# A change to a kernel

A Trainium2 kernel in raw Bass. Each change is traced through the code before it is run; then its result is given, and at the end why.

## The inputs

From the reference program:

~~~python
kernel_name = 'mk_recurrent_d2_jaxref_r8_dbd1b8'
~~~

The reference program's inputs, by name, type and shape:

~~~text
L0_attn_hidden_states: float32 [8, 256, 256]
L0_attn_wq: float32 [256, 256]
L0_attn_bq: float32 [256]
L0_attn_wk: float32 [256, 256]
L0_attn_bk: float32 [256]
L0_attn_wv: float32 [256, 256]
L0_attn_bv: float32 [256]
L0_attn_wo: float32 [256, 256]
L0_attn_bo: float32 [256]
L0_ffn_Wr: float32 [8, 256]
L0_ffn_Wg: float32 [8, 176, 256]
L0_ffn_Wu: float32 [8, 176, 256]
L0_ffn_Wd: float32 [8, 256, 176]
L0_ffn_Wsg: float32 [352, 256]
L0_ffn_Wsu: float32 [352, 256]
L0_ffn_Wsd: float32 [256, 352]
L1_attn_Wq: float32 [2048, 256]
L1_attn_Wk: float32 [2048, 256]
L1_attn_Wv: float32 [2048, 256]
L1_attn_Wg: float32 [2048, 256]
L1_attn_Wo: float32 [256, 2048]
L1_attn_Ws1: float32 [16, 256]
L1_attn_Ws2: float32 [1024, 16]
L1_attn_bs2: float32 [1024]
L1_attn_g_norm_weight: float32 [128]
L1_ffn_rg_w: float32 [16, 256]
L1_ffn_ru_w: float32 [16, 256]
L1_ffn_extra_scale: float32 [16]
L1_ffn_extra_bias: float32 [16]
L1_ffn_Wg: float32 [16, 176, 256]
L1_ffn_Wu: float32 [16, 176, 256]
L1_ffn_Wd: float32 [16, 256, 176]
L1_ffn_Sg: float32 [352, 256]
L1_ffn_Su: float32 [352, 256]
L1_ffn_Sd: float32 [256, 352]
~~~

## The kernel

This version passes the check below. Parts that the changes do not touch are left out, as marked.

~~~python
from contextlib import ExitStack
import numpy as np
import concourse.bass as bass
from concourse import mybir
F32 = mybir.dt.float32
BF16 = mybir.dt.bfloat16
F32R = mybir.dt.float32r
ALU = mybir.AluOpType
ACT = mybir.ActivationFunctionType
AX = mybir.AxisListType
P = 128
BATCH, SEQ, D = 8, 256, 256
TOK = BATCH * SEQ
KC = D // P
TILES = TOK // P
CH = 512
TURNS = TOK // CH
CT = CH // P
ST = SEQ // P
EPS = 1e-5
NEG = -1.0e30
NH0, HD0 = 32, 8
HPQ = 4
PAIRS = NH0 // 2
SLOTS = 2 * PAIRS
# ... lines 26 to 31 stand in the diff
HW = KC * (DK + DK + 2 * DK)
HALF = DK // 2
R1 = 16
SCALE1 = DK ** -0.5
CLAMP = 32.0
PAIR1 = NH1 // 2
RG = 32
RS = 3 * RG
GUW = 2 * F0
EW = KC * GUW + 2 * D
FS_CHUNKS = -(-FS0 // P)
SW = 2 * KC * FS0 + FS_CHUNKS * D
NB0 = TOK * K0 // P + E0 - 1
NB1 = TOK * K1 // P + E1 - 1
BEHIND = 6
LATE = TILES - BEHIND + 1
assert F0 == F1 and FS0 == FS1
RINGX, RINGY, RINGS = 4, 3, 4
RINGT = 4
HCOLS = FS_CHUNKS * P
W0SH = 0
W0Q = W0SH + SW
W0F = W0Q + 4 * KC * D
W1O = NH1 * HW
WCOLS = W1O + NH1 * D
W0V = W1O
W0S = W0F
assert W0V + HPQ * CT * D <= WCOLS and W0F + E0 * EW <= (NH1 - 2) * HW and E1 * EW <= WCOLS
def w1_head(h):
    return (NH1 - 1 - h) * HW
class Count:
    def __init__(self, sem, per, base=0):
        self.sem, self.per, self.base = sem, per, base
    def at(self, turn, n):
        return turn * self.per + (self.base + n)
def build(nc, A, out, phases=3):
    with ExitStack() as ctx:
        def sb(name, shape, dt=F32):
            return ctx.enter_context(nc.sbuf_tensor(name, shape, dt))
        def sem(name):
            return ctx.enter_context(nc.semaphore(name))
        def count(name, per):
            return Count(sem(name), per)
        ps = ctx.enter_context(nc.psum_tensor("ps", [P, 8, 512], F32))
        x_res = sb("x_res", [P, TILES, D])
        weights = sb("weights", [P, WCOLS])
# ... lines 78 to 81 left out
        block_row, first_row = sb("block_row", [P, NB1]), sb("first_row", [P, E1])
        cols = sb("cols", [P, 16])
        bqs = sb("bqs", [P, KC])
        router0 = sb("router0", [P, KC, E0])
        lower0 = sb("lower0", [P, E0 * E0])
# ... lines 87 to 93 left out
        causal = weights[:, W0S + NH1 * M:W0S + NH1 * M + P]
# ... lines 95 to 98 left out
        LEFT = (nc.sbuf_bytes_remaining // 4) - 8
# ... lines 100 to 102 left out
        work = sb("work", [P, LEFT])
        S_AT = LEFT - KC * TOK
        room = {"attention": S_AT, "blocks": S_AT, "stay": S_AT, "slots": S_AT, "experts": S_AT, "route1": LEFT}
        used = {"attention": 0, "blocks": 0, "stay": 0, "slots": SPLIT1, "experts": 0, "route1": S_AT}
# ... lines 107 to 125 left out
        f0_loaded = sem("f0_loaded")
# ... lines 127 to 205 left out
        used["blocks"] = BLOCKS_AT
        NORM0_WORDS = KC * CH + CT * 10
        xb = carve("blocks", RINGX, D)
        yb = carve("blocks", RINGY, D)
        xbT = carve("blocks", 2, 2 * D)
        out_thb = carve("blocks", 2, D)
        h_pad = carve("blocks", 2, HCOLS)
        hbT = carve("blocks", 2, HCOLS)
        th_b = carve("blocks", 2, FS0)
        used["stay"] = max(used["attention"] + NORM0_WORDS, used["blocks"])
# ... lines 216 to 219 left out
        S = work[:, S_AT:LEFT].rearrange("p (c d) -> p c d", c=TILES)
        v0 = weights[:, W0V:W0V + HPQ * CT * D].rearrange("p (j c d) -> p j c d", j=HPQ, c=CT)
        bias_wide = oT0[:, :, 0:P]
        xn_late, xT_late = S[:, 2:2 + TILES - LATE, :], S[:, 8:10, :]
# ... lines 224 to 229 left out
        scores_done = count("scores_done", HEADS2)
# ... lines 231 to 237 left out
        s0_done, s0_ready = count("s0_done", 2), count("s0_ready", 2)
        lg0_done, lg0_copied = count("logits0_done", 1), count("logits0_copied", 1)
        bias_done0, bias_ready0 = sem("out_bias_done"), sem("out_bias_ready")
        xg_zeroed, s_zeroed = sem("xg_zeroed"), sem("s_zeroed")
        class Route:
            def __init__(self, name, experts, top, blocks, words, lower, loop, keep, before=None):
                self.E, self.top, self.NB, self.words, self.lower = experts, top, blocks, words, lower
# ... lines 245 to 260 left out
                used[loop] = max(used[loop], at + blocks * E)
                self.cube = work[:, at:at + blocks * E].rearrange("p (b e) -> p b e", e=E)
# ... lines 263 to 265 left out
                self.blocks, self.start, self.end = carve(loop, E), carve(loop, E), carve(loop, E)
                self.owner = carve(loop, blocks)
                self.coef = carve(keep, top, TILES)
                self.index = carve(keep, top, TILES, dt=mybir.dt.int32)
                self.expert = carve(keep, blocks, dt=mybir.dt.int32)
# ... lines 271 to 350 left out
            def dve_counts(self, dve):
                self.step(dve, dve.tensor_scalar(self.count, self.pos[:, TILES, :], 1.0 / P, (P - 1) / (2.0 * P),
                                                 ALU.mult, ALU.add))
                self.step(dve, dve.tensor_scalar(self.end, self.count, 8388608.0, None, ALU.add))
                self.step(dve, dve.tensor_scalar(self.blocks, self.end, 8388608.0, None, ALU.subtract))
            def dve_starts(self, dve):
                E = self.E
                cube = self.hot[:, 0:E, :]
                low = self.lower[:, :].rearrange("p (e f) -> p e f", e=E)
                self.step(dve, dve.tensor_tensor(cube, low, self.blocks.unsqueeze(1).broadcast_to([P, E, E]), ALU.mult))
                self.step(dve, dve.tensor_reduce(self.start, cube, AX.X, ALU.add))
                self.step(dve, dve.tensor_tensor(self.end, self.start, self.blocks, ALU.add))
            def dve_ranks(self, dve):
                rank = self.pos[:, 0:TILES, :]
                self.step(dve, dve.scalar_tensor_tensor(rank, self.start.unsqueeze(1).broadcast_to([P, TILES, self.E]), float(P),
                                                        rank, ALU.mult, ALU.add))
            def dve_place(self, dve, k):
                rank = self.pos[:, 0:TILES, :]
                self.step(dve, dve.tensor_tensor(self.hot, self.sel[:, k, :, :], rank, ALU.mult))
                self.step(dve, dve.tensor_reduce(self.at[:, k, :], self.hot, AX.X, ALU.add))
            def dve_index(self, dve):
                dve.tensor_copy(self.index, self.at).then_inc(self.slots_ready.sem, 1)
            def dve_slots_of(self, dve, bank):
                self.dve_take_ranks(dve, bank)
                self.dve_counts(dve)
                self.dve_starts(dve)
                self.dve_ranks(dve)
                for k in range(self.top):
                    self.dve_place(dve, k)
                self.dve_index(dve)
            def dve_owners(self, dve):
                E, NB = self.E, self.NB
                cube = self.cube
                dve.wait_ge(self.slots_ready.sem, self.slots_ready.at(0, 1))
                self.step(dve, dve.tensor_tensor(cube, block_row[:, 0:NB].unsqueeze(2).broadcast_to([P, NB, E]),
                                                 self.end.unsqueeze(1).broadcast_to([P, NB, E]), ALU.is_ge))
                self.step(dve, dve.tensor_reduce(self.owner, cube, AX.X, ALU.add))
                dve.tensor_scalar(self.expert, self.owner, float(E - 1), float(self.words), ALU.min, ALU.mult)\
                   .then_inc(self.blocks_ready.sem, 1)
            def pool_scatter(self, pool, rows, c, k, src, done=None):
                pool.indirect_dma_start(out=rows, out_offset=bass.IndirectOffsetOnAxis(ap=self.index[:, k, c:c + 1], axis=0),
                                        in_=src, in_offset=None).then_inc(done or self.scattered.sem, 16)
            def at_all(self):
                return 16 * TILES * self.top
        route0 = Route("layer0", E0, K0, NB0, EW, lower0, "stay", "stay")
        xg0 = nc.dram_tensor("xg0", (NB0 * P, D), F32, kind="Internal").ap()
        yg0 = nc.dram_tensor("yg0", (NB0 * P, D), F32, kind="Internal").ap()
# ... lines 398 to 404 stand in the diff
        xb_loaded = [sem(f"xb_loaded{n}") for n in range(RINGX)]
        y_stored = [sem(f"y_stored{n}") for n in range(RINGY)]
        yk_loaded = [sem(f"yk_loaded{n}") for n in range(2)]
        h_cleared = sem("h_cleared")
        z_step, z_ready, out_th_ready, z_gated, z_mixed, x1_ready = (
            sem(n) for n in ("z_step", "z_ready", "out_th_ready", "z_gated", "z_mixed", "x1_ready"))
        ln_stats, ln_mean, ln_rstd = (carve("stay", *n) for n in ((2, 6), (TILES, 2), (TILES, 2)))
        ln_step, ln_ready, ln_pow, xn1_ready = sem("ln_step"), sem("ln_ready"), sem("ln_pow"), sem("xn1_ready")
        lg1_done, lg1_copied, lg1_gated = sem("lg1_done"), sem("lg1_copied"), sem("lg1_gated")
        def w0(which, kc, a, b):
            at = W0Q + (which * KC + kc) * D
            return weights[:, at + a:at + b]
        def pair_of(s):
            w = s % PAIRS
            return s // PAIRS, w // (PAIRS // 2), (w % (PAIRS // 2)) // 2, (2 * (w % 2), 2 * (w % 2) + 1)
        def head_of(n):
            bb, mt, j, rows = pair_of(n // 2)
            return mt * (NH0 // KC) + rows[n % 2] * HPQ + j
        def pe_queries_keys(pe, t, mt):
            xT = norm0.xT
            if mt == 0:
                pe.wait_ge(norm0.xT_ready.sem, norm0.xT_ready.at(t, KC))
            for which, bank, done in ((0, 2 + mt, q_done), (1, 4 + mt, k_done)):
                for kc in range(KC):
                    last = pe.matmul(ps[:, bank, :], w0(which, kc, mt * P, (mt + 1) * P), xT[:, kc, :],
                                     start=kc == 0, stop=kc == KC - 1)
                last.then_inc(done.sem, 1)
        def pe_attention0(pe, t):
            xT = norm0.xT
            rows7 = ps[:, 7, :]
            def values(half):
                for c in range(2 * half, 2 * half + 2):
                    for kc in range(KC):
                        last = pe.matmul(ps[:, 6 + half, (c % 2) * D:(c % 2 + 1) * D], xT[:, kc, c * P:(c + 1) * P],
                                         w0(2, kc, 0, D), start=kc == 0, stop=kc == KC - 1)
                last.then_inc(v_done.sem, 1)
            def logits(turn):
                for c in range(CT):
                    for kc in range(KC):
                        last = pe.matmul(rows7[:, c * E0:(c + 1) * E0], xT[:, kc, c * P:(c + 1) * P], router0[:, kc, :],
                                         start=kc == 0, stop=kc == KC - 1)
                last.then_inc(lg0_done.sem, 1)
            def bias_row():
                pe.wait_ge(bias_ready0, 1)
                for kc in range(KC):
                    last = pe.matmul(rows7[:, D:2 * D], bias_wide[:, kc, :], w0(3, kc, 0, D), start=kc == 0, stop=kc == KC - 1)
                last.then_inc(bias_done0, 1)
            def beside(s):
# ... lines 453 to 464 left out
                if t == TURNS - 2 and s == 22:
                    pe.wait_ge(o_copied.sem, o_copied.at(t, 1))
                    route0.pe_rank(pe, 6)
                if t < TURNS - 1:
# ... lines 469 to 481 left out
            def scores(s):
                bb, mt, j, rows = pair_of(s)
# ... lines 484 to 491 left out
                heads = [(2 * (s % 2) + hh, qT[32 * r:32 * r + 32, mt, :], kTm[32 * r:32 * r + 32, j, mt, :])
                         for hh, r in enumerate(rows)]
# ... lines 494 to 498 left out
                for bank, q, k in heads:
                    pe.matmul(ps[:, bank, P:BLK], ident_b[:, :], causal_b[:, :], start=False, stop=True,
                              skip_group_check=True).then_inc(scores_done.sem, 1)
# ... lines 502 to 511 left out
            def pv(s):
# ... lines 513 to 515 left out
                if s == PAIRS:
                    if t == 0:
                        pe.wait_ge(bias_ready0, 2)
                    if t < TURNS - 1:
# ... lines 520 to 540 left out
            def project(bb):
                pe.wait_ge(o_ready.sem, o_ready.at(t, bb + 1))
                if t == TURNS - 2 and bb == 0:
# ... lines 544 to 560 left out
            if t < TURNS - 1:
# ... lines 562 to 564 left out
            if t < TURNS - 1:
# ... lines 566 to 568 left out
        def act_attention0(act, t):
# ... lines 570 to 579 left out
            def logits(turn):
                act.wait_ge(lg0_done.sem, lg0_done.at(turn, 1))
                act.copy(route0.logits[:, turn * CT:(turn + 1) * CT, :].rearrange("p c e -> p (c e)"), ps[:, 7, 0:CT * E0])\
# ... lines 583 to 590 left out
            for s in range(SLOTS + LAG):
# ... lines 592 to 609 left out
                if t < TURNS - 1:
# ... lines 611 to 616 left out
                if t == TURNS - 2 and s == 15:
# ... lines 618 to 621 left out
            if t < TURNS - 1:
                queries(t + 1, 0)
                queries(t + 1, 1)
        def dve_attention0(dve, t):
# ... lines 626 to 648 left out
            def keep_out(bb):
                at = t * CT + ST * bb
                dve.wait_ge(s0_done.sem, s0_done.at(t, bb + 1))
                dve.tensor_tensor(S[:, at:at + ST, :], ps[:, 6 + bb, :].rearrange("p (c d) -> p c d", c=ST),
                                  out_bias[:, :].unsqueeze(1).broadcast_to([P, ST, D]), ALU.add).then_inc(s0_ready.sem, 1)
            def x_next(c, n):
                return x_res[:, (t + 1) * CT + c:(t + 1) * CT + c + n, :]
            def beside(s):
                if t == 0 and s == 13:
                    dve.wait_ge(bias_done0, 1)
                    dve.tensor_tensor(out_bias[:, :], ps[:, 7, D:2 * D], out_bias[:, :], ALU.add).then_inc(bias_ready0, 1)
                if t < TURNS - 1:
                    if s == 1:
                        norm0.dve_stats(dve, t + 1, x_next)
                    if s == 3:
                        norm0.dve_scale(dve, t + 1, x_next)
                if t == TURNS - 2:
                    if s == 13:
                        dve.wait_ge(lg0_copied.sem, lg0_copied.at(t + 1, 1))
                        route0.dve_shift(dve, route0.logits, route0.left)
                    if s == 16:
                        route0.dve_softmax(dve)
                    if s == 17:
                        route0.dve_select(dve, 0)
                    if s == 19:
                        route0.dve_select(dve, 1)
                    if s == 20:
                        route0.dve_mask(dve)
                    if s == 24:
                        route0.dve_slots_of(dve, 6)
                    if s == 27:
                        route0.dve_owners(dve)
            if t == 0:
                keys(0, 0)
                keys(0, 1)
            for s in range(SLOTS + LAG):
                if s < SLOTS:
                    b = 2 * (s % 2)
                    sc = ps[:, b:b + 2, :]
                    dve.wait_ge(scores_done.sem, scores_done.at(t, 2 * s + 2))
                    dve.tensor_reduce(nmax[:, s % RING, 0, :], sc[:, :, SEQ:BLK], AX.X, ALU.max, negate=True)\
                       .then_inc(max_ready.sem, 1)
                    dve.tensor_reduce(nmax[:, s % RING, 1, :], sc[:, :, 0:SEQ], AX.X, ALU.max, negate=True)\
                       .then_inc(max_ready.sem, 1)
                if s >= LAG:
                    copy_probs(s - LAG)
                beside(s)
                if s == PAIRS + LAG:
                    inverse(0)
                if s == SLOTS:
                    inverse(1)
            normalise(0)
# ... lines 701 to 709 stand in the diff
        def pe_blocks0(pe):
            offset = {}
            def expert_of(b):
                if b == 0:
                    pe.wait_ge(route0.blocks_ready.sem, route0.blocks_ready.at(0, 1))
                offset[b] = pe.value_load(route0.expert[0:1, b:b + 1], min_val=0, max_val=(E0 - 1) * EW)
            def turn_x(n):
                m = n - NB0 - BEHIND
                if n < NB0:
                    pe.wait_ge(xb_loaded[n % RINGX], 16 * (n // RINGX + 1))
                if n >= 2:
                    pe.wait_ge(x_copied, n - 1)
                if m >= 2:
                    pe.wait_ge(lg1_copied, m - 1)
                if n < UNITS:
                    src = xb[:, n % RINGX, :] if n < NB0 else XN[:, n - NB0, :]
                    for kc in range(KC):
                        last = pe.transpose(ps[:, n % 2, kc * P:(kc + 1) * P], src[:, kc * P:(kc + 1) * P], ident[:, :])
                if m >= 0:
                    pe.wait_ge(xn1_ready, m + 1)
                    for kc in range(KC):
                        last = pe.transpose(ps[:, n % 2, D + kc * P:D + (kc + 1) * P], XN[:, m, kc * P:(kc + 1) * P], ident[:, :])
                last.then_inc(x_turned, 1)
            def logits1(n):
                if n < NB0 + BEHIND:
                    return
                pe.wait_ge(x_copied, n + 1)
                for kc in range(KC):
                    last = pe.matmul(ps[:, n % 2, 0:2 * E1], xbT[:, n % 2, D + kc * P:D + (kc + 1) * P], router1[:, kc, :],
                                     start=kc == 0, stop=kc == KC - 1)
                last.then_inc(lg1_done, 1)
            def gate_up(b):
                pe.wait_ge(x_copied, b + 1)
                if b >= 2:
                    pe.wait_ge(h_ready, b - 1)
                for kc in range(KC):
                    last = pe.matmul(ps[:, 2 + b % 2, 0:GUW], xbT[:, b % 2, kc * P:(kc + 1) * P],
                                     experts0[:, bass.ds(offset[b] + kc * GUW, GUW)], start=kc == 0, stop=kc == KC - 1)
                last.then_inc(gu_done, 1)
            def turn_h(n, chunks):
                pe.wait_ge(h_ready, n + 1)
                if n >= 2:
                    pe.wait_ge(hT_copied, n - 1)
                for f in range(chunks):
                    last = pe.transpose(ps[:, 4 + n % 2, f * P:(f + 1) * P], h_pad[:, n % 2, f * P:(f + 1) * P], ident[:, :])
                last.then_inc(h_turned, 1)
            def down(b):
# ... lines 757 to 760 left out
                pe.matmul(ps[:, 6 + b % 2, 0:D], hbT[:, b % 2, 0:P], experts0[:, bass.ds(offset[b] + at, D)],
                          start=True, stop=False)
                pe.matmul(ps[:, 6 + b % 2, 0:D], hbT[:, b % 2, P:2 * P], experts0[:, bass.ds(offset[b] + (at + D), D)],
                          start=False, stop=True).then_inc(y_done, 1)
            def shared_gate_up(n):
                pe.wait_ge(x_copied, n + 1)
                pe.wait_ge(h_ready, n)
                for which in range(2):
                    for kc in range(KC):
                        at = (2 * kc + which) * FS0
                        last = pe.matmul(ps[:, 2 + which, 0:FS0], xbT[:, n % 2, kc * P:(kc + 1) * P], shared0[:, at:at + FS0],
                                         start=kc == 0, stop=kc == KC - 1)
                last.then_inc(gu_done, 1)
            def shared_down(n):
                pe.wait_ge(hT_copied, n + 1)
                pe.wait_ge(y_copied, n - 1)
                for f in range(FS_CHUNKS):
                    at = 2 * KC * FS0 + f * D
                    last = pe.matmul(ps[:, 6 + n % 2, 0:D], hbT[:, n % 2, f * P:(f + 1) * P], shared0[:, at:at + D],
# ... lines 780 to 906 left out
        def dve_blocks0(dve):
            def hidden(n, width):
# ... lines 909 to 912 left out
                if n == 0:
                    dve.wait_ge(h_cleared, 1)
# ... lines 915 to 1006 left out
        def pool_blocks0(pool):
            def mix(c):
                pool.wait_ge(z_gated, c + 1)
                z = zb[:, c % RINGY, :]
                pool.tensor_tensor(z, z, S[:, c, :], ALU.mult).then_inc(z_mixed, 1)
# ... lines 1012 to 1027 left out
            pool.wait_ge(s0_ready.sem, s0_ready.at(TURNS - 1, 2))
# ... lines 1029 to 1070 left out
        route1 = Route("layer1", E1, K1, NB1, EW, lower1, "route1", "keep1", route0)
        xg1 = nc.dram_tensor("xg1", (NB1 * P, D), F32, kind="Internal").ap()
        yg1 = nc.dram_tensor("yg1", (NB1 * P, D), F32, kind="Internal").ap()
# ... lines 1074 to 1096 left out
        def w1(h, at, n):
            at += w1_head(h % NH1)
            return weights[:, at:at + n]
# ... lines 1100 to 1108 left out
        def pe_slots(pe, t, part, beside=False):
# ... lines 1110 to 1167 left out
            def scores1(pp):
# ... lines 1169 to 1172 left out
                for keys, queries, at in ((slice(0, P), slice(0, SEQ), slice(0, SEQ)),
                                          (slice(P, SEQ), slice(P, SEQ), slice(SEQ, BLK))):
                    for half in range(2):
                        for hh in range(2):
                            rows = slice(HALF * hh, HALF * hh + HALF)
                            last = pe.matmul(ps[:, 4 + hh, at], k[rows, half, keys], q[rows, half, queries],
# ... lines 1179 to 1209 left out
            def project(pp):
# ... lines 1211 to 1214 left out
                for hh in range(2):
                    h = 2 * pp + hh
                    for c in range(ST):
                        last = pe.matmul(ps[:, 7, c * D:(c + 1) * D], ogT[:, hh, c * P:(c + 1) * P],
                                         weights[:, W1O + h * D:W1O + (h + 1) * D], start=h == 0 and c == 0,
# ... lines 1220 to 1288 left out
        def act_slots(act, t, part, beside=False):
# ... lines 1290 to 1384 left out
            act.copy(S[:, bass.ds(t * ST, ST), :], ps[:, 7, :].rearrange("p (c d) -> p c d", c=ST)).then_inc(s1_kept.sem, 1)
        def dve_slots(dve, t, x_next, part, beside=None):
# ... lines 1387 to 1406 left out
            def lower_s1(turn, bank=0):
                dve.wait_ge(s1_upper.sem, s1_upper.at(turn, 1))
                rows = slice(2 * RG, RS)
                dve.tensor_tensor(s1_split[rows, :], ps[rows, bank, 0:SEQ], s1_split[rows, :], ALU.subtract).then_inc(s1_ready.sem, 1)
# ... lines 1411 to 1551 left out
                pool.wait_ge(rms_step.sem, rms_step.at(t, 2 * pp + 2))
                pool.tensor_tensor(comb.rearrange(four), rstd1.rearrange(four), rs.rearrange(four), ALU.mult)\
                    .then_inc(comb_ready.sem, 1)
            for pp in (0,) if part == "first" else range(1, PAIR1 + 1):
                further, ahead, now, behind = steps(pp, part)
                if pp == LAST - 2 and part == "middle":
                    norm1.pool_all(pool, t + 1)
                if behind:
                    rms(pp - 1)
                if ahead:
                    lower_es(pp + 1)
                    rotate(2 * pp + 2)
                if now:
                    pool.wait_ge(okp_ready.sem, okp_ready.at(t, pp + 1))
                    pool.tensor_tensor(qe, okp.rearrange("p c h m -> p c (h m)"), enz[:, pp % 2, :, :], ALU.mult)\
                        .then_inc(qe_ready.sem, 1)
                if ahead:
                    rotate_end(2 * pp + 2)
                    rotate(2 * pp + 3)
                    rotate_end(2 * pp + 3)
                if further:
                    lower_vg(pp + 2)
                if beside is not None:
                    beside(pp)
        x4 = carve("experts", RINGX, D)
        xb4T = carve("experts", 2, D)
        y4 = carve("experts", RINGY, D)
        h4 = carve("experts", 2, HCOLS)
        h4T = carve("experts", 2, HCOLS)
        th4 = carve("experts", 2, FS1)
        out_th4 = carve("experts", 2, D)
        yk4 = carve("experts", 2, K1, D)
        z4 = carve("experts", RINGY, D)
        assert used["experts"] <= S_AT - 256 - SW
        shared1 = work[:, S_AT - 256 - SW:S_AT - 256]
        experts1 = weights[:, 0:E1 * EW]
        UNITS1 = NB1 + TILES
        F1_PARTS = PAIR1 + (E1 * EW - W1O + 2 * D - 1) // (2 * D)
        def again(sem, done):
            return Count(sem, 0, done)
        x4_turned, x4_copied = again(x_turned, UNITS + BEHIND), again(x_copied, UNITS + BEHIND)
        gu4_done, th4_ready, half4_step, h4_ready, h4_turned, h4T_copied, y4_done, y4_copied = (
            again(n, UNITS) for n in (gu_done, th_ready, half_step, h_ready, h_turned, hT_copied, y_done, y_copied))
        x4_loaded = [again(xb_loaded[n], 16 * len(range(n, NB0, RINGX))) for n in range(RINGX)]
        y4_stored = [again(y_stored[n], 16 * len(range(n, NB0, RINGY))) for n in range(RINGY)]
# ... lines 1597 to 1603 stand in the diff
                offset[b] = pe.value_load(route1.expert[0:1, b:b + 1], min_val=0, max_val=(E1 - 1) * EW)
            def turn_x(n):
                pe.wait_ge(x4_loaded[n % RINGX].sem, x4_loaded[n % RINGX].at(0, 16 * (n // RINGX + 1)))
                if n >= 2:
                    pe.wait_ge(x4_copied.sem, x4_copied.at(0, n - 1))
                for kc in range(KC):
                    last = pe.transpose(ps[:, n % 2, kc * P:(kc + 1) * P], x4[:, n % RINGX, kc * P:(kc + 1) * P], ident[:, :])
                last.then_inc(x4_turned.sem, 1)
            def gate_up(b):
                pe.wait_ge(x4_copied.sem, x4_copied.at(0, b + 1))
                if b >= 2:
                    pe.wait_ge(h4_ready.sem, h4_ready.at(0, b - 1))
                for kc in range(KC):
                    last = pe.matmul(ps[:, 2 + b % 2, 0:GUW], xb4T[:, b % 2, kc * P:(kc + 1) * P],
                                     experts1[:, bass.ds(offset[b] + kc * GUW, GUW)], start=kc == 0, stop=kc == KC - 1)
                last.then_inc(gu4_done.sem, 1)
            def turn_h(n, chunks):
                pe.wait_ge(h4_ready.sem, h4_ready.at(0, n + 1))
                if n >= 2:
                    pe.wait_ge(h4T_copied.sem, h4T_copied.at(0, n - 1))
                for f in range(chunks):
                    last = pe.transpose(ps[:, 4 + n % 2, f * P:(f + 1) * P], h4[:, n % 2, f * P:(f + 1) * P], ident[:, :])
                last.then_inc(h4_turned.sem, 1)
            def down(b):
                pe.wait_ge(h4T_copied.sem, h4T_copied.at(0, b + 1))
                if b >= 2:
                    pe.wait_ge(y4_copied.sem, y4_copied.at(0, b - 1))
                at = KC * GUW
                pe.matmul(ps[:, 6 + b % 2, 0:D], h4T[:, b % 2, 0:P], experts1[:, bass.ds(offset[b] + at, D)],
                          start=True, stop=False)
                pe.matmul(ps[:, 6 + b % 2, 0:D], h4T[:, b % 2, P:2 * P], experts1[:, bass.ds(offset[b] + (at + D), D)],
                          start=False, stop=True).then_inc(y4_done.sem, 1)
            def shared_gate_up(n):
                pe.wait_ge(x4_copied.sem, x4_copied.at(0, n + 1))
                pe.wait_ge(h4_ready.sem, h4_ready.at(0, n))
                for which in range(2):
                    for kc in range(KC):
                        at = (2 * kc + which) * FS1
                        last = pe.matmul(ps[:, 2 + which, 0:FS1], xb4T[:, n % 2, kc * P:(kc + 1) * P], shared1[:, at:at + FS1],
                                         start=kc == 0, stop=kc == KC - 1)
                last.then_inc(gu4_done.sem, 1)
            def shared_down(n):
                pe.wait_ge(h4T_copied.sem, h4T_copied.at(0, n + 1))
                pe.wait_ge(y4_copied.sem, y4_copied.at(0, n - 1))
                for f in range(FS_CHUNKS):
# ... lines 1649 to 1657 left out
            for b in range(NB1):
                if b + 1 < NB1:
# ... lines 1660 to 1668 left out
            down(NB1 - 2)
            turn_h(NB1 - 1, 2)
            pe.wait_ge(sh1_loaded.sem, sh1_loaded.at(0, 16))
            for c in range(TILES):
                n = NB1 + c
# ... lines 1674 to 1676 left out
                if c == 0:
                    down(NB1 - 1)
# ... lines 1679 to 1682 left out
        def act_blocks1(act):
# ... lines 1684 to 1688 left out
            def tanh(n, width):
# ... lines 1690 to 1692 left out
                act.activation(th4[:, n % 2, 0:width], ps[:, 2 + (n % 2 if n < NB1 else 0), 0:width], ACT.Tanh, scale=0.5)\
# ... lines 1694 to 1709 left out
            for b in range(NB1):
# ... lines 1711 to 1714 left out
            copy_y(NB1 - 2)
            for c in range(TILES):
                n = NB1 + c
# ... lines 1718 to 1720 left out
                if c == 0:
                    copy_y(NB1 - 1)
# ... lines 1723 to 1727 left out
        def dve_blocks1(dve):
            def hidden(n, width):
                routed = n < NB1
# ... lines 1731 to 1733 left out
                if n == 0:
                    dve.wait_ge(h4_cleared.sem, h4_cleared.at(0, 1))
# ... lines 1736 to 1746 left out
            def combine(c):
                n = NB1 + c
# ... lines 1749 to 1754 left out
                for k in range(1, K1):
                    done, at = (z4_step, c * (K1 - 2) + k) if k < K1 - 1 else (z4_ready, c + 1)
# ... lines 1757 to 1760 left out
            def gate_out(c):
# ... lines 1762 to 1765 left out
                dve.tensor_tensor(z, z, S[:, c, :], ALU.mult).then_inc(z4_mixed.sem, 1)
# ... lines 1767 to 1771 left out
            for b in range(NB1):
# ... lines 1773 to 1775 left out
            copy_h(NB1 - 1)
            for c in range(TILES):
                hidden(NB1 + c, FS1)
                if c >= 2:
                    gate_out(c - 2)
                if c >= 1:
                    combine(c - 1)
                if c >= 2:
                    add_out(c - 2)
            combine(TILES - 1)
            for c in (TILES - 2, TILES - 1):
                gate_out(c)
                add_out(c)
        def pool_blocks1(pool):
            def fetch(c):
                if c >= 2:
                    pool.wait_ge(z4_ready.sem, z4_ready.at(0, c - 1))
                for k in range(K1):
                    pool.indirect_dma_start(out=yk4[:, c % 2, k, :], out_offset=None, in_=yg1[:, :],
                                            in_offset=bass.IndirectOffsetOnAxis(ap=route1.index[:, k, c:c + 1], axis=0))\
                        .then_inc(yk4_loaded[c % 2].sem, 16)
            for n in range(RINGY):
                pool.wait_ge(y4_stored[n].sem, y4_stored[n].at(0, 16 * len(range(n, NB1, RINGY))))
            for c in range(TILES):
                fetch(c)
        block = ctx.enter_context(nc.Block())
        first_loads = [(ident, "ident"), (cols, "cols")]
        const_loads = [(causal, "causal"), (router0, "router0"),
                       (lower0, "lower0"), (lower1, "lower1"), (router1, "router1"), (rope, "rope"),
                       (keep_a, "keep_a"), (keep_w, "keep_w"), (s1w, "s1w"),
                       (weights[0:RS, W0S:W0S + NH1 * M], "s2w")]
        row_loads = [(expert_rows[:, 0, :], "extra_scale"),
                     (expert_rows[:, 1, :], "extra_bias"),
                     (out_bias[:, :], "bo"), (block_row[:, :], "block_row"), (first_row[:, :], "first_row")]
        NCONST = 16 * (len(const_loads) + len(row_loads))
        w1_loaded = [sem(f"w1_loaded{n}") for n in range(PAIR1)]
        wo1_loaded = sem("wo1_loaded")
        f1_loaded = sem("f1_loaded")
        stored = sem("stored")
        @block.sync
        def _(sp):
            def load_pair(pp):
                at = w1_head(2 * pp + 1)
                sp.dma_start(weights[:, at:at + 2 * HW], A["w1"][:, at:at + 2 * HW]).then_inc(w1_loaded[pp], 16)
            x_tiles = A["x"].rearrange("b (c p) d -> p (b c) d", p=P)
            sp.dma_start(x_res[:, 0:CT, :], x_tiles[:, 0:CT, :]).then_inc(x_first, 16)
            for dst, name in first_loads:
                sp.dma_start(dst[tuple(slice(None) for _ in dst.shape)], A[name]).then_inc(first_loaded, 16)
            for dst, name in const_loads:
                sp.dma_start(dst[tuple(slice(None) for _ in dst.shape)], A[name]).then_inc(consts_loaded, 16)
# ... lines 1826 to 1842 stand in the diff
                sp.dma_start(xb[:, b % RINGX, :], xg0[b * P:(b + 1) * P, :]).then_inc(xb_loaded[b % RINGX], 16)
            def store_block(b):
                sp.wait_ge(y_copied, b + 1)
                sp.dma_start(yg0[b * P:(b + 1) * P, :], yb[:, b % RINGY, :]).then_inc(y_stored[b % RINGY], 16)
            sp.wait_ge(prob_turned.sem, prob_turned.at(TURNS - 1, HEADS2))
            sp.wait_ge(route0.scattered.sem, route0.scattered.at(0, route0.at_all()))
            for b in range(RINGX):
                load_block(b)
            for b in range(NB0):
                if b == 2:
                    sp.wait_ge(y_copied, 1)
                    sp.dma_start(weights[:, W1O:WCOLS], A["wo1"]).then_inc(wo1_loaded, 16)
                if b + RINGX < NB0:
                    load_block(b + RINGX)
                if b >= 2:
                    store_block(b - 2)
            store_block(NB0 - 2)
            store_block(NB0 - 1)
            for pp in range(1, PAIR1):
                if w1_head(2 * pp + 1) < W0Q:
                    sp.wait_ge(y_done, UNITS)
                load_pair(pp)
            for t in range(BATCH):
                sp.wait_ge(norm1.xn_ready.sem, norm1.xn_ready.at(t, ST))
                sp.dma_start(xn1[t * SEQ:(t + 1) * SEQ, :].rearrange("(c p) d -> p c d", p=P), norm1.xn).then_inc(xn1_stored, 16)
                sp.wait_ge(xn1_stored, 16 * (t + 1))
                for c in range(ST * t, ST * t + ST):
                    if c >= RINGS:
                        sp.wait_ge(xs_scattered[c % RINGS], 16 * K1 * (c // RINGS))
                    sp.dma_start(xs[:, c % RINGS, :], xn1[c * P:(c + 1) * P, :]).then_inc(xs_loaded[c % RINGS], 16)
            for pp in range(PAIR1):
                a, b = w1_head(2 * pp + 1), w1_head(2 * pp + 1) + 2 * HW
                sp.wait_ge(vg_done.sem, vg_done.at(SEQ_END, 2 * pp + 2))
                sp.dma_start(weights[:, a:b], A["f1"][:, a:b]).then_inc(f1_loaded, 16)
            for pp in range(F1_PARTS - PAIR1):
                a, b = W1O + 2 * pp * D, min(W1O + 2 * (pp + 1) * D, E1 * EW)
                sp.wait_ge(out1_done.sem, out1_done.at(SEQ_END, pp + 1))
                sp.dma_start(weights[:, a:b], A["f1"][:, a:b]).then_inc(f1_loaded, 16)
            def load_block(n):
                if n >= RINGX:
                    sp.wait_ge(x4_turned.sem, x4_turned.at(0, n - RINGX + 1))
                src = xg1[n * P:(n + 1) * P, :] if n < NB1 else xn1[(n - NB1) * P:(n - NB1 + 1) * P, :]
                sp.dma_start(x4[:, n % RINGX, :], src).then_inc(x4_loaded[n % RINGX].sem, 16)
            def store_block(b):
                sp.wait_ge(y4_copied.sem, y4_copied.at(0, b + 1))
# ... lines 1888 to 1895 left out
            sp.dma_start(shared1, A["sh1"]).then_inc(sh1_loaded.sem, 16)
            for b in range(NB1):
# ... lines 1898 to 1901 left out
            store_block(NB1 - 2)
            store_block(NB1 - 1)
            x_out = out.rearrange("b (c p) d -> p (b c) d", p=P)
            for c in range(TILES):
                if NB1 + c + RINGX < UNITS1:
                    load_block(NB1 + c + RINGX)
# ... lines 1908 to 1912 left out
        def _(pool):
# ... lines 1914 to 1921 left out
            rows = slice(RG, 2 * RG)
            pool.tensor_tensor(s2_split[rows, :], weights[rows, W0S:W0S + NH1 * M], s2_split[rows, :], ALU.subtract).then_inc(s2_lower, 1)
            pool.wait_ge(s2_lower, 1)
            pool.memset(S, 0.0).then_inc(s_zeroed, 1)
            pool.memset(ones_b[:, :], 1.0).then_inc(pow_rows, 1)
            for t in range(1, TURNS):
                norm0.pool_all(pool, t)
            pool.wait_ge(xg_zeroed, 16 * ZERO_PARTS)
            pool.wait_ge(route0.slots_ready.sem, route0.slots_ready.at(0, 1))
            for c in range(TILES):
                for k in range(K0):
                    pool.wait_ge(scores_done.sem, scores_done.at(TURNS - 1, 2 * (c * K0 + k) + 1))
                    route0.pool_scatter(pool, xg0[:, :], c, k, XN[:, c, :])
            pool.wait_ge(pv_done.sem, pv_done.at(TURNS - 1, HEADS2))
            pool.wait_ge(prob_turned.sem, prob_turned.at(TURNS - 1, HEADS2))
            pool.memset(h_pad, 0.0).then_inc(h_cleared, 1)
# ... lines 1938 to 1953 left out
            pool.memset(h4, 0.0).then_inc(h4_cleared.sem, 1)
            pool_blocks1(pool)
        @block.vector
        def _(dve):
# ... lines 1958 to 1971 left out
            for t in range(TURNS):
# ... lines 1973 to 2016 left out
                    route1.dve_place(dve, 1)
                if pp == RANK_PAIR + 3 and place == "masks":
                    route1.dve_place(dve, 2)
                if pp == RANK_PAIR + 4 and place == "gates":
                    route1.dve_place(dve, 3)
                if pp == RANK_PAIR + 4 and place == "masks":
                    route1.dve_index(dve)
                if pp == RANK_PAIR + 4 and place == "end":
                    route1.dve_owners(dve)
            def next_tokens(t):
                return lambda c, n: x_res[:, (t + 1) * ST + c:(t + 1) * ST + c + n, :]
            dve_slots(dve, 0, next_tokens(0), "middle", choosing)
            dve_slots(dve, 1, next_tokens(1), "middle", placing)
            with dve.Fori(2, SEQ_END) as t:
                dve_slots(dve, t, lambda c, n: x_res[:, bass.ds((t + 1) * ST + c, n), :], "middle")
            dve_slots(dve, SEQ_END, None, "last")
            dve_blocks1(dve)
        @block.scalar
        def _(act):
            act.dma_start(weights[:, W0Q:W0F], A["w0"]).then_inc(w0_loaded, 16)
            norm0.act_all(act, 0)
            act.wait_ge(bias_done, 7)
            act.wait_ge(pow_rows, 6)
            act.wait_ge(consts_loaded, NCONST)
            act.copy(tri_r[:, :], keep_w[:, 0:P])
            act.copy(s2_split[:, :], weights[0:RS, W0S:W0S + NH1 * M]).then_inc(s2_upper, 1)
            for t in range(TURNS):
                act_attention0(act, t)
            act_blocks0(act)
            act_slots(act, 0, "first")
            act_slots(act, 0, "middle", True)
            act_slots(act, 1, "middle")
            with act.Fori(2, SEQ_END) as t:
                act_slots(act, t, "middle")
            act_slots(act, SEQ_END, "last")
            act_blocks1(act)
        @block.tensor
        def _(pe):
            pe.wait_ge(first_loaded, 16 * len(first_loads))
            norm0.pe_all(pe, 0)
            pe.wait_ge(w0_loaded, 16)
            pe_queries_keys(pe, 0, 0)
            pe_queries_keys(pe, 0, 1)
            pe.wait_ge(consts_loaded, NCONST)
            pe.wait_ge(bias_done, 5)
# ... lines 2062 to 2068 stand in the diff
            pe_slots(pe, 1, "middle", True)
            with pe.Fori(2, SEQ_END) as t:
                pe_slots(pe, t, "middle")
            pe_slots(pe, SEQ_END, "last")
            pe_blocks1(pe)
def _constants():
    p = np.arange(P)
    tri_jt = (p[:, None] <= p[None, :]).astype(np.float32)
    one = np.ones((P, P), np.float32)
    bias = np.where(p[None, :] > p[:, None], np.float32(NEG), np.float32(0)).astype(np.float32)
    keep = np.concatenate([tri_jt, one, tri_jt], 1)
    inv_freq = 1.0 / np.float32(10000.0) ** (np.arange(0, DK, 2, dtype=np.float32) / np.float32(DK))
    ang = (np.arange(SEQ, dtype=np.float32)[:, None] * inv_freq[None, :].astype(np.float32)).astype(np.float32)
    cos, sin = np.cos(ang).T.astype(np.float32), np.sin(ang).T.astype(np.float32)
    def lower(e):
        n = np.arange(e)
        return np.ascontiguousarray(np.broadcast_to((n[None, :] < n[:, None]).astype(np.float32).reshape(1, e * e), (P, e * e)))
    return {
        "ident": np.eye(P, dtype=np.float32),
        "causal": bias,
        "lower0": lower(E0), "lower1": lower(E1),
        "rope": np.stack([np.concatenate([a, a], 0) for a in (cos, sin, -sin)], 1),
        "keep_a": keep * np.float32(SCALE1), "keep_w": keep,
    }
def _chunks(w_t):
    return w_t.reshape(KC, P, -1).transpose(1, 0, 2)
def _down(wd, chunks):
    f = wd.shape[-1]
    rows = np.concatenate([np.swapaxes(wd, -1, -2), np.zeros((*wd.shape[:-2], chunks * P - f, D), wd.dtype)], -2)
    return np.moveaxis(rows.reshape(*wd.shape[:-2], chunks, P, D), -2, -3).reshape(*wd.shape[:-2], P, chunks * D)
def _experts(wg, wu, wd):
    gu = np.concatenate([wg, wu], 1)
    e, n, _ = gu.shape
    gu = gu.reshape(e, n, KC, P).transpose(0, 3, 2, 1).reshape(e, P, KC * n)
    return np.concatenate([gu, _down(wd, 2)], 2).transpose(1, 0, 2).reshape(P, -1)
def _shared(sg, su, sd):
    gu = np.stack([sg, su], 0).reshape(2, -1, KC, P).transpose(3, 2, 0, 1).reshape(P, -1)
    return np.concatenate([gu, _down(sd, -(-sd.shape[1] // P))], 1)
def layout(i):
    c = _constants()
    p = np.arange(P)
    mask = ((p[:, None] // HD0) % HPQ == np.arange(HPQ)[None, :]).astype(np.float32)
    col = [i["L0_attn_" + n].reshape(KC, P).T for n in ("bq", "bk", "bv", "bo")]
    c["cols"] = np.concatenate([mask, *col, i["L1_attn_g_norm_weight"].reshape(DK, 1), np.zeros((P, 3), np.float32)], 1)
    c["x"] = i["L0_attn_hidden_states"]
    c["w0"] = np.stack([_chunks(i["L0_attn_" + n].T) for n in ("wq", "wk", "wv", "wo")], 1).reshape(P, -1)
    c["f0"] = _experts(i["L0_ffn_Wg"], i["L0_ffn_Wu"], i["L0_ffn_Wd"])
    c["sh0"] = _shared(i["L0_ffn_Wsg"], i["L0_ffn_Wsu"], i["L0_ffn_Wsd"])
    c["bo"] = i["L0_attn_bo"]
    c["block_row"] = np.arange(NB1, dtype=np.float32)
# ... lines 2119 to 2138 left out
def kernel(**inputs):
# ... lines 2140 to 2143 left out
    A = {k: nc.dram_tensor("in_" + k, v.shape, mybir.dt.from_np(v.dtype), kind="ExternalInput").ap()
         for k, v in arrays.items()}
    out = nc.dram_tensor("out_x", (BATCH, SEQ, D), F32, kind="ExternalOutput").ap()
    build(nc, A, out)
    r = run_bass_kernel_spmd(nc, [{"in_" + k: v for k, v in arrays.items()}], core_ids=[0])
    return r.results[0]["out_x"]
~~~

## The check

Each version is built for the chip and then run in the instruction-level simulator with its race detector on. The run must end, and the outputs must be finite and agree with the reference within bounds. A version can fail by a data race, a semaphore race, a deadlock, NaN or inf, wrong values, a read of memory that it has not written, or a refusal by the build. The simulator fills memory that was never written with NaN and refuses most reads of bytes that still belong to an earlier tile. The race detector takes semaphore waits and drains, with what follows from them, as order. Queue order serves between TensorE's matmuls and transposes, except in the row-tile case below; on another engine it does not order a compute instruction's write after an earlier compute instruction's read, whatever the distance. It also counts as data races, when nothing orders them, two engines on one PSUM bank and 32-partition quadrant, reads included; two matmuls from different row tiles of one tiling mode into one bank and quadrant; and two Pool instructions in which different Q7 cores both read or both write the same 16 partitions, the cores being counted from each operand's start partition. A wait on an engine's compute instruction covers its earlier compute instructions. Most reads of SBUF or PSUM bytes last written under another tensor's name are refused, padding included.

## Change 1, to the kernel above

~~~diff
--- before.py
+++ after.py
@@ -26,6 +26,7 @@
 BLK = 3 * P
 RING = 3
 LAG = 2
+ZB = TILES // 4
 E0, F0, K0, FS0 = 8, 176, 2, 352
 E1, F1, K1, FS1 = 16, 176, 4, 352
 NH1, DK, M = 16, 128, 64
@@ -398,7 +399,7 @@
         experts0 = weights[:, W0F:W0F + E0 * EW]
         shared0 = weights[:, W0SH:W0SH + SW]
         UNITS = NB0 + TILES
-        ZERO_PARTS = -(-NB0 // TILES) - (-NB1 // TILES)
+        ZERO_PARTS = -(-NB0 // ZB) - (-NB1 // ZB)
         x_turned, x_copied, gu_done, th_ready = sem("x_turned"), sem("x_copied"), sem("gu_done"), sem("th_ready")
         half_step, h_ready, h_turned, hT_copied = sem("half_step"), sem("h_ready"), sem("h_turned"), sem("hT_copied")
         y_done, y_copied = sem("y_done"), sem("y_copied")
@@ -701,9 +702,9 @@
             normalise(1)
             if t < TURNS - 1:
                 keys(t + 1, 0)
-            if t == 0:
+            keep_out(0)
+            if t == TURNS - 1:
                 dve.wait_ge(xg_zeroed, 16 * ZERO_PARTS)
-            keep_out(0)
             keep_out(1)
             if t < TURNS - 1:
                 keys(t + 1, 1)
@@ -1597,7 +1598,7 @@
         yk4_loaded = [again(yk_loaded[n], 16 * K0 * TILES // 2) for n in range(2)]
         z4_ready, out_th4_ready, z4_gated, z4_mixed, x2_ready = (
             again(n, TILES) for n in (z_ready, out_th_ready, z_gated, z_mixed, x1_ready))
-        h4_cleared, z4_step, sh1_loaded = again(h_cleared, 1), again(z_step, 0), again(f0_loaded, 32)
+        h4_cleared, z4_step, sh1_loaded = again(h_cleared, 1), again(z_step, 0), again(f0_loaded, 16 * (E0 + 1))
         def pe_blocks1(pe):
             offset = {}
             def expert_of(b):
@@ -1826,17 +1827,26 @@
             for dst, name in row_loads:
                 sp.dma_start(dst, A[name].partition_broadcast(P)).then_inc(consts_loaded, 16)
             sp.dma_start(x_res[:, CT:TILES, :], x_tiles[:, CT:TILES, :]).then_inc(x_loaded, 16)
-            load_pair(0)
-            sp.dma_start(shared0, A["sh0"]).then_inc(f0_loaded, 16)
             sp.wait_ge(s2_lower, 1)
             sp.wait_ge(bias_done, 6)
-            sp.dma_start(experts0, A["f0"]).then_inc(f0_loaded, 16)
             sp.wait_ge(s_zeroed, 1)
+            slot = 8
             for rows, blocks in ((xg0, NB0), (xg1, NB1)):
-                for b0 in range(0, blocks, TILES):
-                    b1 = min(b0 + TILES, blocks)
-                    sp.dma_start(rows[b0 * P:b1 * P, :].rearrange("(b p) d -> p b d", p=P), S[:, 0:b1 - b0, :])\
+                for b0 in range(0, blocks, ZB):
+                    b1 = min(b0 + ZB, blocks)
+                    sp.wait_ge(scores_done.sem, scores_done.at(0, 2 * slot))
+                    sp.dma_start(rows[b0 * P:b1 * P, :].rearrange("(b p) d -> p b d", p=P), S[:, TILES - ZB:TILES - ZB + b1 - b0, :])\
                       .then_inc(xg_zeroed, 16)
+                    slot += 2
+            for e in range(E0):
+                sp.wait_ge(scores_done.sem, scores_done.at(0, 2 * slot))
+                sp.dma_start(weights[:, W0F + e * EW:W0F + (e + 1) * EW], A["f0"][:, e * EW:(e + 1) * EW]).then_inc(f0_loaded, 16)
+                slot += 4
+            sp.wait_ge(scores_done.sem, scores_done.at(0, 2 * slot))
+            sp.dma_start(shared0, A["sh0"]).then_inc(f0_loaded, 16)
+            slot += 4
+            sp.wait_ge(scores_done.sem, scores_done.at(0, 2 * slot))
+            load_pair(0)
             def load_block(b):
                 if b >= RINGX:
                     sp.wait_ge(x_turned, b - RINGX + 1)
@@ -2062,7 +2072,7 @@
             pe.wait_ge(pow_rows, 7)
             for t in range(TURNS):
                 pe_attention0(pe, t)
-            pe.wait_ge(f0_loaded, 32)
+            pe.wait_ge(f0_loaded, 16 * (E0 + 1))
             pe_blocks0(pe)
             pe_slots(pe, 0, "first")
             pe_slots(pe, 0, "middle")
~~~

### Trace

1. The diff, hunk by hunk.
 - `ZB = TILES // 4`: new constant, 4.
 - `ZERO_PARTS`: the count of zeroing DMAs behind `xg_zeroed`.
 - `dve_attention0`: the `xg_zeroed` wait moves from before `keep_out(0)` at t == 0 to between `keep_out(0)` and `keep_out(1)` at t == 3. It concerns S.
 - `sh1_loaded`: base of `f0_loaded` goes from 32 to `16 * (E0 + 1)`.
 - SP: zeroing reads `S[:, TILES - ZB:...]` in pieces of 4 blocks. Expert weights come as 8 DMAs, then `sh0`, then `load_pair(0)`, all paced by `scores_done`.
 - PE: the wait on `f0_loaded` before `pe_blocks0` becomes `16 * (E0 + 1)`.

2. Counts. NB0 = 2048*2/128 + 7 = 39 and NB1 = 2048*4/128 + 15 = 79. `ZERO_PARTS` = 10 + 20 = 30. The loop over `range(0, 39, 4)` gives 10 trips, the last with b1 - b0 = 3. `range(0, 79, 4)` gives 20, the last also with 3. That is 30 increments of 16, or 480, and both waiters ask for exactly 480. No partial count is waited on.

3. Shapes. The first trip reads `S[:, 12:16, :]` and writes rows 0 to 511 of `xg0`, viewed as [128, 4, 256]. The last `xg0` trip reads `S[:, 12:15, :]` into rows 4608 to 4991. The last `xg1` trip covers blocks 76 to 78. Source and destination agree, and no index passes tile 15. Every DRAM row is zeroed once.

4. Can the pacing deadlock? SLOTS = 32, and `scores_done` increments once per head with two heads per slot, so `HEADS2` is taken as 64 per turn and 256 in total (its definition is left out; the wait `at(t, 2 * s + 2)` at s = 31 reaches 64). Zero pieces wait at slots 8, 10, ..., 66, that is counts 16 to 132. The last falls in turn 2. Experts wait at slots 68, 72, ..., 96, counts 136 to 192. `sh0` waits for 200 and `load_pair(0)` for 208, both in turn 3 and under 256. The attention turns wait for the x and constant loads, which SP issues before the paced part. PE waits for `f0_loaded` only after the turn loop. The DVE wait at t = 3 needs DMAs issued by count 132, before turn 3 starts at 192. No cycle appears in the printed lines.

5. Weight buffers. SW = 4*352 + 3*256 = 2176, W0Q = 2176, W0F = 4224, EW = 1216. Expert e covers 4224 + 1216e onward, and the last ends at 13952. `load_pair(0)` writes 14336 to 16384 (HW = 1024), and `v0` starts at 16384. Attention weights lie in 2176 to 4224. The three destinations are disjoint from these. `s2w` and `causal` sit inside the expert range, but the waits on `s2_lower` and `bias_done` 6 that preceded the old expert load still precede the new ones.

6. Do the consumers cover all nine weight DMAs? E0 = 8 experts plus `sh0` give 9*16 = 144, and PE waits for 144. `sh1_loaded.at(0, 16)` then becomes 160, which only the `sh1` load completes. `load_pair(0)` still posts to its own `w1_loaded[0]`. This holds.

7. Is S in tiles 12 to 15 zero and untouched while 30 DMAs read it? `pool.memset(S, 0.0)` posts `s_zeroed`, and SP waits for it before the first piece. On DVE, `keep_out(bb)` writes `S[:, at:at + ST, :]` with `at = t * CT + ST * bb`.
 - t = 0: tiles 0:2 and 2:4. These no longer meet the zero source, so dropping the wait there is sound.
 - t = 1: tiles 4:6 and 6:8.
 - t = 2: tiles 8:10 and 10:12. Still clear, although zero DMAs are being issued in this turn.
 - t = 3: `keep_out(0)` writes tiles 12:14 and `keep_out(1)` writes 14:16.
 Both writes of turn 3 land in the zero source.

8. Where is the wait in turn 3? The new order is `keep_out(0)`, then `if t == TURNS - 1: dve.wait_ge(xg_zeroed, 16 * ZERO_PARTS)`, then `keep_out(1)`. The wait guards tiles 14:16 only. The write to 12:14 runs ahead of it. Could some other chain order the 30 DMA reads before that write?
 - `keep_out(0)` waits for `s0_done.at(3, 1)`, posted by PE. PE reached turn 3 after posting count 132, which released the last DMA for issue. This only allows the issue and does not show completion. The Trainium skill's page on DMA says that the ordering available is the completion semaphore with its full increment.
 - Pool waits for `xg_zeroed` before its scatters. After that wait its printed increments are `scattered` and, after all `pv_done` of turn 3, `h_cleared` and later ones. `norm0.pool_all` for turns 1 to 3 comes before the wait. SP reads `scattered` only after turn 3's `prob_turned`. Nothing printed carries Pool's knowledge back to DVE or PE inside turn 3.
 - SP itself never waits for `xg_zeroed`. Its later DMAs on `f0_loaded` are awaited by PE only after all attention turns.
 The left-out attention lines could hold other waits, but an increment that follows an `xg_zeroed` wait would have to come from Pool, and nothing printed has DVE or PE wait for one inside turn 3.

9. Does the same gap touch the DRAM side? Scatters into `xg0` follow Pool's wait for 480, which covers the zero writes of both buffers. `xg1` is scattered still later on Pool. That side closes on `pool.wait_ge(xg_zeroed, 16 * ZERO_PARTS)`.

10. Weighing. Counts, shapes, weight regions and pacing hold. The zero pieces read `S[:, 12:14, :]`, and DVE overwrites it in turn 3 with no wait on their completion, the wait standing one line too late. In time the last DMA probably finishes well before, so values would likely be right, but a detector that takes only semaphore waits and drains, with what follows from them, as order should report the unordered read and write on every schedule. The forecast is a data race on S between the zeroing DMAs and `keep_out(0)` at t = 3.

Verdict before the run: it fails with a data race (chance of passing: 4 in 100).

### Result

The version failed with a data race.

~~~text
RaceCondition: Single-core race (core 0)
WRITE(work) without proper synchronization with prior op READ(work) that updates xg_zeroed to 464, but this WRITE only waited on xg_zeroed >= 0. The prior op is SDMA packets on HWDGE queue of SP (qSPDynamicHW) engines 0,1,2,3,4,5,6,7,8,9,10,11,12,13,14,15 (#47 on engine 0).
Prior Instruction I-131 :  SP DMACopy wait:S[scores_done]>=128 out=[dt.float32@xg1_set+2359296:[[256, 128], [32768, 4], [1, 256]]] in=[dt.float32@work_set+23015:[[24039, 128], [256, 4], [1, 256]]] queue=qSPDynamicHW mode=Copy oob_is_err=True cce_op=AluOpType.bypass single_packet=False ant_dge_precooked=True  update:S[xg_zeroed]+=16
Current Instruction I-4376 : DVE TensorTensor wait:S[s0_done]>=7 out=[dt.float32@work_set+23015:[[24039, 128], [1, 512]]] in=[dt.float32@ps_set+3072:[[4096, 128], [1, 512]], dt.float32@out_bias_set:[[256, 128], [0, 2], [1, 256]]] op=AluOpType.add  update:S[s0_ready]++1
~~~

## Trying a fix

Step 8 found this fault. The write I-4376 is `keep_out(0)` at t = 3, as `s0_done`>=7 shows, and the read I-131 is the zeroing DMA into `xg1` paced by `scores_done`>=128. Both start at `work` offset 23015, tile 12. The `xg_zeroed` wait must precede `keep_out(0)`.

~~~diff
--- before.py
+++ after.py
@@ -703,7 +703,7 @@
             if t < TURNS - 1:
                 keys(t + 1, 0)
-            keep_out(0)
             if t == TURNS - 1:
                 dve.wait_ge(xg_zeroed, 16 * ZERO_PARTS)
+            keep_out(0)
             keep_out(1)
             if t < TURNS - 1:
~~~

DVE now waits for all 480 before either write of turn 3, so the reads of tiles 12 to 15 are complete; earlier turns write only tiles 0 to 11. The last zeroing DMA needs `scores_done` 132, reached in turn 2, so the wait cannot close a cycle. What remains is a second fault that the first hid, for instance another use of S in a left-out line, or of the weight regions now loaded later. Chance of passing: 88 in 100.

The patched version passed the check.

The run confirms that the wait before `keep_out(0)` removes the reported race and that no deadlock or hidden second fault shows under the check; the patched version was not run on a chip. The patch cures the fault. It adds no more order than needed: all 30 pieces read tiles 12 and 13, so the full 480 is owed. The moved zero source, the paced loads and the wait's place in turn 3 remain.

## Why change 1 failed

The rule is the check's: semaphore waits order a write after a DMA's read. The Trainium skill's DMA page likewise makes the full completion increment the ordering available.

Before the change the zero source began at tile 0, and the wait stood before `keep_out(0)` at t = 0, ahead of the first write to it.

The chip has no such order either. Harm is unclear: the reported DMA may issue once the last scores of turn 1 are done, and the last zeroing DMA early in turn 2, so both have likely finished by the write in turn 3. A late read would put finite nonzero data into rows meant as zero. Not run.

The trace in hindsight. The forecast was right. Step 8 decided it: the wait "guards tiles 14:16 only", and release by `scores_done` allows issue and does not show completion. Step 7 had placed the turn 3 writes in the zero source.

Steps 7 and 8 hold on a recount.

Step 4 took 64 scores per turn from a left-out definition, and step 8 allowed for left-out attention lines; the message, with its `xg_zeroed >= 0`, confirms that no chain reached DVE. Step 9 placed the `xg1` scatters on unprinted Pool lines. The pass of the patched version settles the doubts over deadlock, weight regions and the 144 and 160 counts, as far as the simulator goes.

To carry over. When a DMA's source is moved to another part of a buffer and its completion wait is moved with it, list every later write to the new source range and check that the wait, or an order that follows from it, stands before each. A semaphore that paces the issue of the DMA does not show that its read is complete.
